# GRU start-up reworked: biases spread on the TensorEngine, the first four steps seeded from on-chip projections, and load and projection order changed

A Trainium2 kernel in Tile, reviewed for correctness before it was run.

## The reference

~~~python
import numpy as np
import jax
import jax.numpy as jnp
def _softmax(x, axis=-1):
    return jax.nn.softmax(x, axis=axis)
def _gelu(x):
    return jax.nn.gelu(x, approximate=True)
def _silu(x):
    return jax.nn.silu(x)
def _sigmoid(x):
    return jax.nn.sigmoid(x)
def _layernorm(x, axis=-1, eps=1e-05):
    m = jnp.mean(x, axis=axis, keepdims=True)
    v = jnp.var(x, axis=axis, keepdims=True)
    return (x - m) / jnp.sqrt(v + eps)
def _scatter_add(tgt, idx, src, axis=0):
    return tgt.at[idx].add(src)
def _segment_sum(src, seg, n):
    return jax.ops.segment_sum(src, seg, n)
kernel_name = 'mk_adaln_ffn_d1_seqx_r4_c4f3bc'
def setup_inputs(seed: int=0):
    np.random.seed(seed)
    _w = jnp.asarray
    def _rec_inputs():
        import jax
        import jax.numpy as jnp
        _rk = jax.random.key(seed)
        x = -1.394e-06 + 0.9999 * jax.random.normal(jax.random.fold_in(_rk, 1), (8, 256, 512), jnp.float32)
        _lenS = 256 - jax.random.randint(jax.random.fold_in(_rk, 7), (8,), 0, max(1, 256 // 4) + 1, jnp.int32)
        _lenS2 = 256 - jax.random.randint(jax.random.fold_in(_rk, 8), (8,), 0, max(1, 256 // 4) + 1, jnp.int32)
        cond_2048 = -0.00499425 + 1.0058 * jax.random.normal(jax.random.fold_in(_rk, 11), (8, 512), jnp.float32)
        return (x, cond_2048)
    x, cond_2048 = _rec_inputs()
    def _L0_cond_setup():
        import jax, jax.numpy as jnp
        import numpy as np
        B, T, D = (16, 128, 512)
        key = jax.random.key(seed)
        k0, k1, k2, k3 = jax.random.split(key, 4)
        scale = 1.0 / np.sqrt(D)
        return {'initial_state': jax.random.normal(k0, (B, D), jnp.float32), 'inputs': jax.random.normal(k1, (B, T, D), jnp.float32), 'W_ih': jax.random.normal(k2, (D, 3 * D), jnp.float32) * scale, 'W_hh': jax.random.normal(k3, (D, 3 * D), jnp.float32) * scale, 'b_ih': jnp.zeros((3 * D,), jnp.float32), 'b_hh': jnp.zeros((3 * D,), jnp.float32)}
    _L0_cond_all = _L0_cond_setup()
    _L0_cond_in = {k: v for k, v in _L0_cond_all.items() if k in ('W_ih', 'W_hh', 'b_ih', 'b_hh')}
    del _L0_cond_all
    def _L0_ffn_setup():
        import jax, jax.numpy as jnp
        import numpy as np
        H = 512
        E = 8
        TOPK = 2
        I_MOE = 256
        I_SH = 1024
        def _silu_and_mul(gu):
            g, u = jnp.split(gu, 2, axis=-1)
            return jax.nn.silu(g) * u
        key = jax.random.key(seed)
        ks = jax.random.split(key, 6)
        s = lambda *sh: 1.0 / np.sqrt(sh[-2])
        hidden_states = jax.random.normal(ks[0], (2, 256, H), dtype=jnp.float32)
        w_gate = jax.random.normal(ks[1], (H, E), dtype=jnp.float32) * (1.0 / np.sqrt(H))
        w_gate_up = jax.random.normal(ks[2], (E, H, 2 * I_MOE), dtype=jnp.float32) * (1.0 / np.sqrt(H))
        w_down = jax.random.normal(ks[3], (E, I_MOE, H), dtype=jnp.float32) * (1.0 / np.sqrt(I_MOE))
        w_sh_gate_up = jax.random.normal(ks[4], (H, 2 * I_SH), dtype=jnp.float32) * (1.0 / np.sqrt(H))
        w_sh_down = jax.random.normal(ks[5], (I_SH, H), dtype=jnp.float32) * (1.0 / np.sqrt(I_SH))
        return {'hidden_states': hidden_states, 'w_gate': w_gate, 'w_gate_up': w_gate_up, 'w_down': w_down, 'w_sh_gate_up': w_sh_gate_up, 'w_sh_down': w_sh_down}
    _L0_ffn_all = _L0_ffn_setup()
    _L0_ffn_in = {k: v for k, v in _L0_ffn_all.items() if k in ('w_gate', 'w_gate_up', 'w_down', 'w_sh_gate_up', 'w_sh_down')}
    del _L0_ffn_all
    return {'x': x, 'cond_2048': cond_2048, 'L0_cond_W_ih': _L0_cond_in['W_ih'], 'L0_cond_W_hh': _L0_cond_in['W_hh'], 'L0_cond_b_ih': _L0_cond_in['b_ih'], 'L0_cond_b_hh': _L0_cond_in['b_hh'], 'L0_ffn_w_gate': _L0_ffn_in['w_gate'], 'L0_ffn_w_gate_up': _L0_ffn_in['w_gate_up'], 'L0_ffn_w_down': _L0_ffn_in['w_down'], 'L0_ffn_w_sh_gate_up': _L0_ffn_in['w_sh_gate_up'], 'L0_ffn_w_sh_down': _L0_ffn_in['w_sh_down']}
def reference(x, cond_2048, L0_cond_W_ih, L0_cond_W_hh, L0_cond_b_ih, L0_cond_b_hh, L0_ffn_w_gate, L0_ffn_w_gate_up, L0_ffn_w_down, L0_ffn_w_sh_gate_up, L0_ffn_w_sh_down):
    import jax
    import jax.numpy as jnp
    def _L0_cond_ref(initial_state, inputs, W_ih, W_hh, b_ih, b_hh):
        import jax, jax.numpy as jnp
        import numpy as np
        B, T, D = (16, 128, 512)
        def cell(h, x):
            gi = x @ W_ih + b_ih
            gh = h @ W_hh + b_hh
            i_r, i_z, i_n = jnp.split(gi, 3, axis=-1)
            h_r, h_z, h_n = jnp.split(gh, 3, axis=-1)
            r = jax.nn.sigmoid(i_r + h_r)
            z = jax.nn.sigmoid(i_z + h_z)
            n = jnp.tanh(i_n + r * h_n)
            h_new = (1.0 - z) * n + z * h
            return (h_new, h_new)
        xs = jnp.swapaxes(inputs, 0, 1)
        _, hs = jax.lax.scan(cell, initial_state, xs)
        return jnp.swapaxes(hs, 0, 1)
    def _L0_ffn_ref(hidden_states, w_gate, w_gate_up, w_down, w_sh_gate_up, w_sh_down):
        import jax, jax.numpy as jnp
        import numpy as np
        H = 512
        E = 8
        TOPK = 2
        I_MOE = 256
        I_SH = 1024
        def _silu_and_mul(gu):
            g, u = jnp.split(gu, 2, axis=-1)
            return jax.nn.silu(g) * u
        orig_shape = hidden_states.shape
        x = hidden_states.reshape(-1, orig_shape[-1])
        router_logits = x @ w_gate
        probs = jax.nn.softmax(router_logits, axis=-1)
        topk_w, topk_ids = jax.lax.top_k(probs, TOPK)
        topk_w = topk_w / jnp.sum(topk_w, axis=-1, keepdims=True)
        combine = jnp.sum(topk_w[..., None] * jax.nn.one_hot(topk_ids, E, dtype=x.dtype), axis=1)
        gu = jnp.einsum('th,ehf->etf', x, w_gate_up)
        act = _silu_and_mul(gu)
        eo = jnp.einsum('eti,eih->eth', act, w_down)
        routed = jnp.einsum('te,eth->th', combine, eo)
        shared = _silu_and_mul(x @ w_sh_gate_up) @ w_sh_down
        return (routed + shared).reshape(orig_shape)
    x = x + _L0_ffn_ref(_L0_cond_ref(cond_2048, x, L0_cond_W_ih, L0_cond_W_hh, L0_cond_b_ih, L0_cond_b_hh), L0_ffn_w_gate, L0_ffn_w_gate_up, L0_ffn_w_down, L0_ffn_w_sh_gate_up, L0_ffn_w_sh_down)
    return x
_drawn_inputs = setup_inputs
def setup_inputs(seed=0):
    import zlib
    import numpy as np
    out = dict(_drawn_inputs(seed))
    spreads = {'L0_cond_b_ih': (0.0, 0.1), 'L0_cond_b_hh': (0.0, 0.339)}
    factors = {}
    for name, (base, spread) in spreads.items():
        noise = np.random.default_rng([zlib.crc32(name.encode()), seed]).standard_normal(out[name].shape)
        drawn = base * np.exp(spread * noise) if base else spread * noise
        out[name] = jnp.asarray(drawn.astype(out[name].dtype))
    for name, factor in factors.items():
        out[name] = (out[name] * factor).astype(out[name].dtype)
    return out
~~~

## The kernel before

This version passed the check below.

~~~python
from collections import deque
from contextlib import ExitStack
import concourse.bass as bass
import concourse.tile as tile
from concourse import mybir
from concourse.masks import make_identity, make_upper_triangular
from concourse._compat import with_exitstack
F32 = mybir.dt.float32
BF16 = mybir.dt.bfloat16
I32 = mybir.dt.int32
AF = mybir.ActivationFunctionType
ALU = mybir.AluOpType
AX = mybir.AxisListType
PSUM = bass.MemoryType.PSUM
P = 128
TS = 16
SC = 4
NS = 2
NH = 4
@with_exitstack
def kernel_body(
    ctx: ExitStack,
    tc: tile.TileContext,
    x: bass.AP,
    h0: bass.AP,
    w_ih: bass.AP,
    w_hh: bass.AP,
    b_ih: bass.AP,
    b_hh: bass.AP,
    w_gate: bass.AP,
    w_gate_up: bass.AP,
    w_down: bass.AP,
    w_sh_gate_up: bass.AP,
    w_sh_down: bass.AP,
    out: bass.AP,
):
    nc = tc.nc
    B, T, D = x.shape
    G3 = w_ih.shape[1]
    E = w_gate.shape[1]
    IM = w_down.shape[1]
    ISH = w_sh_down.shape[0]
    NQ = D // P
    NB = T // TS
    NSH = ISH // IM
    NF = IM // P
    assert B * TS == P and D == 512 and G3 == 3 * D and IM == 256 and ISH % IM == 0
    NTOK = B * T
    NT = (2 * NTOK - E) // P + E
    NM = NTOK // P
    NW = NQ + NF
    assert NT <= P and E * NW == 2 * 2 * 3 * NQ
    const = ctx.enter_context(tc.tile_pool(name="const", bufs=1))
    wts = ctx.enter_context(tc.tile_pool(name="wts", bufs=1))
    xpool = ctx.enter_context(tc.tile_pool(name="xpool", bufs=3))
    state = ctx.enter_context(tc.tile_pool(name="state", bufs=1))
    two = ctx.enter_context(tc.tile_pool(name="two", bufs=2))
    three = ctx.enter_context(tc.tile_pool(name="three", bufs=3))
    dram = ctx.enter_context(tc.tile_pool(name="dram", bufs=1, space=bass.MemoryType.DRAM))
    ps_gru = ctx.enter_context(tc.tile_pool(name="ps_gru", bufs=1, space=PSUM))
    ps_mm = ctx.enter_context(tc.tile_pool(name="ps_mm", bufs=3, space=PSUM))
    ps_o = ctx.enter_context(tc.tile_pool(name="ps_o", bufs=2, space=PSUM))
    ctx.enter_context(tc.manual_schedule())
    x_tiles = {}
    NG = 4
    turns = [(j, c, slice(32 * j + TS * c, 32 * j + TS * (c + 1))) for j in range(4) for c in range(2)]
    def load_x(k):
        xt = xpool.tile([P, NG, P], F32, tag="x", name=f"x_{k}")
        v = x.rearrange("(g c) t (j m) -> j c t g m", c=2, j=4)
        for j, c, ps in turns:
            nc.sync.dma_start(xt[ps], v[j, c, k * TS : (k + 1) * TS])
        x_tiles[k] = xt
    def load_x_plain(k):
        xt = xpool.tile([P, D], F32, tag="x", name=f"x_{k}")
        nc.sync.dma_start(xt, x[:, k * TS : (k + 1) * TS, :])
        x_tiles[k] = xt
    we = wts.tile([P, E, NW, D], F32, name="we")
    wih = we[:, E - 2 : E].rearrange("p e w n -> p (e w n)").rearrange("p (q n) -> p q n", q=NQ)
    whh = we[:, E - 4 : E - 2].rearrange("p e w n -> p (e w n)").rearrange("p (q n) -> p q n", q=NQ)
    bias = const.tile([P, G3], F32, name="bias")
    bias_h = we[:, 0, 0:2].rearrange("p w n -> p (w n)")
    load_x_plain(0)
    for q in range(NQ):
        nc.sync.dma_start(wih[:, q], w_ih.rearrange("(p q) n -> q p n", q=NQ)[q])
    load_x_plain(1)
    w_hh_v = w_hh.rearrange("(q p) n -> p q n", p=P)
    for g in (0, 2, 1):
        cols = slice(g * D, (g + 1) * D)
        nc.sync.dma_start(whh[:, :, cols], w_hh_v[:, :, cols])
    h = state.tile([P, NQ, 32], F32, name="h")
    nc.vector.memset(h, 0.0)
    h0v = h0.rearrange("b (q j i) -> b j q i", q=NQ, j=4)
    for j in range(4):
        nc.scalar.dma_start(h[32 * j : 32 * j + B], h0v[:, j])
    seed_bias = we[:, 2, 0, 0 : 3 * P].rearrange("p (a m) -> p a m", a=3)
    seed_bias_h = we[:, 2, 1, 0 : 2 * P].rearrange("p (a m) -> p a m", a=2)
    for tile_, b, n in ((seed_bias, b_ih, 3), (seed_bias_h, b_hh, 2)):
        nc.vector.memset(tile_, 0.0)
        v = b[0 : n * D].rearrange("(a q j i) -> j (a q) i", a=n, q=NQ, j=4)
        for j in range(4):
            nc.scalar.dma_start(
                tile_[32 * j : 32 * j + B].rearrange("b a (q i) -> b (a q) i", q=NQ),
                v[j].partition_broadcast(B),
            )
    nc.scalar.activation(const.tile([P, 1], F32, name="warm"), h[:, 0, B : B + 1], AF.Sigmoid)
    wg = wts.tile([P, NQ, 32], F32, name="wg")
    nc.vector.memset(wg, 0.0)
    wsu = [wts.tile([P, NQ, 2, IM], F32, name=f"wsu_{c}") for c in range(NSH)]
    wsd = [wts.tile([P, NF, D], F32, name=f"wsd_{c}") for c in range(NSH)]
    loads = deque()
    def load(*parts, by=nc.gpsimd):
        def issue():
            for tile_, src in parts:
                by.dma_start(tile_, src)
        loads.append(issue)
    def load_shared():
        load((wg[:, :, 0:E], w_gate.rearrange("(q p) e -> p q e", p=P)))
        up = w_sh_gate_up.rearrange("d (two c f) -> two c d f", two=2, f=IM)
        down = w_sh_down.rearrange("(c f p) n -> c p f n", p=P, f=NF)
        for c in range(NSH):
            for two_i in range(2):
                src = up[two_i, c].rearrange("(q p) f -> p q f", p=P)
                for qs in (slice(0, NQ // 2), slice(NQ // 2, NQ)):
                    load((wsu[c][:, qs, two_i, :], src[:, qs]))
            for f in range(NF):
                load((wsd[c][:, f, :], down[c][:, f, :]))
    def load_expert(e, by=nc.gpsimd):
        for q in range(NQ):
            load((we[:, e, q, :], w_gate_up[e, q * P : (q + 1) * P, :]), by=by)
        for f in range(NF):
            load((we[:, e, NQ + f, :], w_down[e, f * P : (f + 1) * P, :]), by=by)
    seeds = [const.tile([P, SC, 2 * P], F32, name=f"seeds_{i}") for i in range(NS)]
    seeds_n = const.tile([P, SC, P], F32, name="seeds_n")
    seed_hn = const.tile([P, P], F32, name="seed_hn")
    states = [const.tile([P, NQ, 32], F32, name=f"hT_{i}") for i in range(NH)]
    nc.vector.memset(seeds[0], 0.0)
    ident = const.tile([P, P], F32, name="ident")
    make_identity(nc, ident)
    banks = {g: ps_gru.tile([P, D], F32, name=f"ps_{g}") for g in "rnz"}
    for bank in banks.values():
        zeros = seeds[0][:, 0, :]
        nc.tensor.matmul(bank[:, 0 : 2 * P], zeros[:, 0:P], zeros, start=True, stop=True)
    xT_of = {}
    def turn_x_plain(k):
        ps = ps_o.tile([P, NQ, P], F32, tag="po", name=f"xTp_{k}")
        xt = x_tiles.pop(k)
        for q in range(NQ):
            nc.tensor.transpose(ps[:, q, :], xt.rearrange("p (m q) -> p q m", q=NQ)[:, q], ident)
        xT_of[k] = two.tile([P, NG, NQ, 32], F32, tag="xrT", name=f"xT_{k}")
        nc.vector.tensor_copy(
            xT_of[k].rearrange("p g q s -> p q g s"), ps.rearrange("p q (g s) -> p q g s", g=NG)
        )
    turn_x_plain(0)
    for st in [seed_hn, *seeds[1:], seeds_n, *states]:
        nc.vector.memset(st, 0.0)
    tri = const.tile([P, P], BF16, name="tri")
    make_upper_triangular(nc, tri, val=1.0, diag=False)
    ones = const.tile([P, P], BF16, name="ones")
    nc.gpsimd.memset(ones, 1.0)
    before = const.tile([P, E, E], F32, name="before")
    upto = const.tile([P, E, E], F32, name="upto")
    nc.gpsimd.memset(before, 0.0)
    nc.gpsimd.memset(upto, 0.0)
    for e in range(E):
        if e:
            nc.gpsimd.memset(before[:, e, 0:e], 1.0)
        nc.gpsimd.memset(upto[:, e, 0 : e + 1], 1.0)
    def counting(name, n, base, step, channel):
        i = const.tile([P, n], I32, name=f"{name}_i")
        nc.gpsimd.iota(i, [[step, n]], base=base, channel_multiplier=channel)
        f = const.tile([P, n], F32, name=name)
        nc.vector.tensor_copy(f, i)
        return f
    part = counting("part", 1, 0, 0, 1)
    first_place = counting("first_place", E, 0, NTOK, 0)
    full = counting("full", NM, 0, P, 0)
    behind = counting("behind", 1, P - 1, 0, -1)
    nowhere = counting("nowhere", 1, E * NTOK, 0, 1)
    row_of = counting("row_of", 1, 0, 0, 1)
    seq_i = const.tile([P, 1], I32, name="seq_i")
    nc.gpsimd.iota(seq_i, [[0, 1]], base=0, channel_multiplier=1)
    nc.vector.tensor_scalar(seq_i, seq_i, TS.bit_length() - 1, None, ALU.arith_shift_right)
    nc.vector.tensor_scalar(seq_i, seq_i, T - TS, None, ALU.mult)
    nc.vector.tensor_tensor(row_of, row_of, seq_i, ALU.add)
    said = [const.tile([P, 2, 2], F32, name=f"said_{i}") for i in range(2)]
    said_idle = const.tile([P, 2], F32, name="said_idle")
    nc.vector.memset(said_idle, 0.0)
    nc.vector.tensor_copy(said_idle[:, 0:1], row_of)
    any_0 = const.tile([P, E], F32, name="any_0")
    place_0 = const.tile([P, E], F32, name="place_0")
    sel = const.tile([P, E], F32, name="sel")
    nc.vector.tensor_reduce(
        sel, ident.rearrange("p (q x) -> p x q", q=4)[:, 0:E, :], AX.X, ALU.add
    )
    gi = const.tile([P, 4, 3, P], F32, name="gi")
    gi_dram = [
        [
            dram.tile([4, B, TS, P], F32, name=f"gid_n_{i}"),
            dram.tile([4, B, TS, 2 * P], F32, name=f"gid_rz_{i}"),
        ]
        for i in range(NB)
    ]
    b_hn = b_hh[2 * D : G3].rearrange("(q j i) -> j q i", q=NQ, j=4)
    for j in range(4):
        nc.gpsimd.dma_start(
            seed_hn[32 * j : 32 * j + B].rearrange("b (q i) -> b q i", q=NQ),
            b_hn[j].partition_broadcast(B),
        )
    rows = dram.tile([B, T, D], F32, name="rows")
    listed = dram.tile([E * NM + 1, P, 2], F32, name="listed")
    vacant = we[:, 1, 0].rearrange("p (l v) -> p l v", v=2)[:, 0:P]
    lanes = we[:, 1, 1, 0:P].bitcast(I32)
    nc.gpsimd.iota(lanes, [[T, B], [1, TS]], base=0, channel_multiplier=0)
    nc.vector.memset(vacant[:, :, 1], 0.0)
    nc.vector.tensor_copy(vacant[:, :, 0], lanes)
    load((listed[0 : E * NM], vacant), (listed[E * NM : E * NM + 1], vacant[0:1]))
    spare = deque()
    def for_transposes(shape, name):
        spare.rotate(-1)
        n = shape[0] * (shape[1] if len(shape) > 1 else 1)
        bank = spare[0][:, 0:n]
        return bank if len(shape) == 1 else bank.rearrange("p (a b) -> p a b", b=shape[1])
    def transpose_x(k):
        xT = two.tile([P, NG, NQ, 32], F32, tag="xrT", name=f"xT_{k}")
        nc.vector.transpose(
            xT.rearrange("p g q s -> p (g q s)"), x_tiles.pop(k).rearrange("p g (i q) -> p g q i", q=NQ)
        )
        xT_of[k] = xT
        if k + 1 < NB:
            load_x(k + 1)
    def multiply(ps, lhs, rhs, start, stop):
        for c in range(4):
            nc.tensor.matmul(
                ps[32 * c : 32 * c + 32],
                lhs(c),
                rhs,
                start=start,
                stop=stop,
                skip_group_check=True,
            )
    def columns(t_):
        return lambda c: t_[:, 32 * c : 32 * c + 32]
    MM, TR = 0.86, 0.12
    HALVES = (slice(0, D // 2), slice(D // 2, D))
    def matmul_piece(issue, end=None):
        def part(cols, last):
            issue(cols)
            if last and end is not None:
                end()
        return (
            MM,
            lambda: part(slice(0, D), True),
            [(MM / 2, lambda i=i: part(HALVES[i], i == 1)) for i in range(2)],
        )
    def project(k, g):
        box = {}
        def issue(q, cols):
            if q == 0 and cols.start == 0:
                box["ps"] = ps_mm.tile([P, D], F32, tag="mm", name=f"gip_{k}_{g}")
            multiply(
                box["ps"][:, cols],
                lambda c: xT_of[k][:, c, q, :],
                wih[:, q, g * D + cols.start : g * D + cols.stop],
                start=(q == 0 and cols.start == 0),
                stop=(q == NQ - 1 and cols.stop == D),
            )
        def by_group(t_):
            return t_.rearrange("p (q j i) -> p j q i", q=NQ, j=4)
        def end():
            to = gi[:, :, g, :].rearrange("p j (q i) -> p j q i", q=NQ)
            if k:
                biases = by_group(bias[:, g * D : (g + 1) * D])
                nc.vector.tensor_tensor(to, by_group(box["ps"]), biases, ALU.add)
            else:
                nc.vector.tensor_copy(to, by_group(box["ps"]))
            if g > 0:
                to = gi_dram[k][g % 2].rearrange("j b t n -> (b t) j n")
                projected.add((k, "rzn"[g]))
                by = nc.sync if k else nc.scalar
                if g == 1:
                    by.dma_start(to.rearrange("p j (a n) -> p j a n", a=2), gi[:, :, 0:2, :])
                else:
                    by.dma_start(to, gi[:, :, 2, :])
        return [
            matmul_piece(lambda cols, q=q: issue(q, cols), end if q == NQ - 1 else None)
            for q in range(NQ)
        ]
    projected = set()
    def load_seeds(c, of="nz"):
        k, o = divmod(c * SC, TS)
        steps = slice(o, o + SC)
        for g in of:
            assert (k, g) in projected
            tile_, src = (seeds_n, gi_dram[k][0]) if g == "n" else (seeds[c % NS], gi_dram[k][1])
            for j in range(4):
                by = nc.sync if c else nc.scalar
                by.dma_start(tile_[32 * j : 32 * j + B], src[j, :, steps, :])
    def add_bias(by, tile_, gates):
        biases = seed_bias[:, gates].rearrange("p a m -> p (a m)")
        by.tensor_tensor(
            tile_, tile_, biases.unsqueeze(1).broadcast_to(list(tile_.shape)), ALU.add
        )
    def turn_seeds(c):
        if c < TS // SC:
            add_bias(nc.vector, seeds_n, slice(2, 3))
        nT_of[c] = two.tile([P, SC, NQ, 32], F32, tag="nT", name=f"nT_{c}", bufs=1)
        nc.vector.transpose(
            nT_of[c].rearrange("p t q b -> p (t q b)"), seeds_n.rearrange("p t a -> p (t a)")
        )
    nT_of = {}
    def open_gate(n, g):
        if n >= T:
            return
        c, t = divmod(n, SC)
        src = {"r": seeds[c % NS][:, t, 0:P], "z": seeds[c % NS][:, t, P : 2 * P], "n": seed_hn}
        nc.scalar.copy(banks[g][:, 0:P], src[g])
    whh_v = whh.rearrange("p q (a k j i) -> p q a j k i", a=3, k=NQ, j=4)
    hc_of = {}
    def hc_of_block(k):
        return hc_of[k // 2][:, NG * (k % 2) : NG * (k % 2) + NG]
    def step(n):
        k, t = divmod(n, TS)
        c, ts = divmod(n, SC)
        hT, new = states[n % NH], states[(n + 1) % NH][:, :, 0:B]
        for g, bank in banks.items():
            a = "rzn".index(g)
            for q in range(NQ):
                for j in range(4):
                    nc.tensor.matmul(
                        bank[32 * j : 32 * j + B, 0:P].rearrange("b (k i) -> b k i", k=NQ),
                        hT[:, q, 0:B],
                        whh_v[:, q, a, j, :],
                        start=False,
                        stop=(q == NQ - 1),
                        skip_group_check=True,
                    )
        def turned(g):
            gT = state.tile([P, NQ, 32], F32, tag=f"{g}T", name=f"{g}T_{n}")
            nc.vector.transpose(gT.rearrange("p a b -> p (a b)"), banks[g][:, 0:P])
            return gT[:, :, 0:B]
        def made(name):
            return state.tile([P, NQ, B], F32, tag=name, name=f"{name}_{n}")
        gr = turned("r")
        r = made("r")
        nc.scalar.activation(r, gr, AF.Sigmoid)
        open_gate(n + 1, "r")
        gn = turned("n")
        nt = made("nt")
        nc.vector.tensor_tensor(nt, gn, r, ALU.mult)
        open_gate(n + 1, "n")
        nc.vector.tensor_tensor(nt, nT_of[c][:, ts, :, 0:B], nt, ALU.add)
        nn = made("nn")
        nc.scalar.activation(nn, nt, AF.Tanh)
        gz = turned("z")
        z = made("z")
        nc.scalar.activation(z, gz, AF.Sigmoid)
        open_gate(n + 1, "z")
        hn = made("hn")
        nc.vector.tensor_tensor(hn, hT[:, :, 0:B], nn, ALU.subtract)
        nc.vector.tensor_tensor(hn, z, hn, ALU.mult)
        nc.vector.tensor_tensor(new, nn, hn, ALU.add)
        if t == 0 and k % 2 == 0:
            hc_of[k // 2] = two.tile([P, 2 * NG, NQ, 32], F32, tag="hc", name=f"hc_{k // 2}")
        nc.gpsimd.tensor_copy(
            hc_of_block(k).rearrange("p g q (c t) -> p q g c t", t=TS)[:, :, :, :, t],
            new.rearrange("p q (g c) -> p q g c", c=2),
        )
    lg_of, rank_of, any_of, places_of, chosen, weight_of = {}, {}, {}, {}, {}, {}
    count = const.tile([P, E], BF16, name="count")
    def choose(k):
        hc = hc_of_block(k)
        ps = ps_mm.tile([P, P + E], F32, tag="mm", name=f"lgp_{k}")
        for q in range(NQ):
            nc.tensor.matmul(
                ps[32 * q : 32 * q + 32, 0:P], wg[:, q, :], hc[:, :, q, :], start=True, stop=True
            )
        parts = two.tile([P, P], F32, tag="parts", name=f"parts_{k}", bufs=1)
        nc.scalar.copy(parts, ps[:, 0:P])
        lg_of[k] = ps, parts
    def sum_logits(k):
        ps, parts = lg_of[k]
        multiply(ps[:, P : P + E], columns(parts), sel, start=True, stop=True)
        lg = two.tile([P, E], F32, tag="lg", name=f"lg_{k}")
        nc.scalar.copy(lg, ps[:, P : P + E])
        lg_of[k] = lg
    def order_experts(k):
        lg = lg_of[k]
        of_j = lg.unsqueeze(1).broadcast_to([P, E, E])
        of_e = lg.unsqueeze(2).broadcast_to([P, E, E])
        gt = two.tile([P, E, E], F32, tag="gt", name=f"gt_{k}", bufs=1)
        eq = two.tile([P, E, E], F32, tag="eq", name=f"eq_{k}", bufs=1)
        nc.vector.tensor_tensor(gt, of_j, of_e, ALU.is_gt)
        nc.vector.tensor_tensor(eq, of_j, of_e, ALU.is_equal)
        nc.vector.tensor_tensor(eq, eq, before, ALU.mult)
        nc.vector.tensor_tensor(gt, gt, eq, ALU.add)
        rank = two.tile([P, E], F32, tag="rank", name=f"rank_{k}")
        nc.vector.tensor_reduce(rank, gt, AX.X, ALU.add)
        rank_of[k] = rank
    def weigh(k):
        lg, rank = lg_of.pop(k), rank_of.pop(k)
        ch = two.tile([P, 2, E], F32, tag="ch", name=f"ch_{k}")
        for i in range(2):
            nc.vector.tensor_scalar(ch[:, i, :], rank, float(i), None, ALU.is_equal)
        any_ = two.tile([P, E], BF16, tag="any", name=f"any_{k}")
        nc.vector.tensor_tensor(any_, ch[:, 0, :], ch[:, 1, :], ALU.add)
        any_of[k] = any_
        gap8 = two.tile([P, E], F32, tag="gap8", name=f"gap8_{k}")
        nc.vector.tensor_tensor(gap8, ch[:, 0, :], ch[:, 1, :], ALU.subtract)
        nc.vector.tensor_tensor(gap8, gap8, lg, ALU.mult)
        gap = two.tile([P, 1], F32, tag="gap", name=f"gap_{k}")
        nc.vector.tensor_reduce(gap, gap8, AX.X, ALU.add)
        w2 = two.tile([P, 2], F32, tag="w2", name=f"w2_{k}")
        nc.scalar.activation(w2[:, 0:1], gap, AF.Sigmoid)
        nc.scalar.activation(w2[:, 1:2], gap, AF.Sigmoid, scale=-1.0)
        chosen[k] = ch
        weight_of[k] = w2
    def give_places(k):
        any_ = any_of.pop(k)
        ps = ps_mm.tile([P, E], F32, tag="mm", name=f"posp_{k}")
        multiply(ps, columns(tri), any_, start=True, stop=(k == 0))
        if k:
            multiply(ps, columns(ones), count, start=False, stop=True)
        place = two.tile([P, E], F32, tag="place", name=f"place_{k}")
        nc.vector.tensor_tensor(place, ps, first_place, ALU.add)
        ch, w2 = chosen.pop(k), weight_of.pop(k)
        nc.vector.tensor_tensor(ch, ch, place.unsqueeze(1).broadcast_to([P, 2, E]), ALU.mult)
        plf = two.tile([P, 2], F32, tag="plf", name=f"plf_{k}")
        nc.vector.tensor_reduce(plf, ch, AX.X, ALU.add)
        pl = two.tile([P, 2], I32, tag="pl", name=f"pl_{k}")
        nc.vector.tensor_copy(pl, plf)
        nc.vector.tensor_scalar(
            said[k % 2][:, :, 0], row_of.broadcast_to([P, 2]), float(k * TS), None, ALU.add
        )
        nc.vector.tensor_copy(said[k % 2][:, :, 1], w2)
        if k:
            nc.vector.tensor_tensor(count, count, any_, ALU.add)
        else:
            nc.vector.tensor_copy(count, any_)
            nc.vector.tensor_copy(any_0, any_)
            nc.vector.tensor_scalar(place_0, place, behind, None, ALU.add)
        places_of[k] = pl
    def enter(k, i):
        pl = places_of[k]
        nc.gpsimd.indirect_dma_start(
            out=listed.rearrange("r p v -> (r p) v"),
            out_offset=bass.IndirectOffsetOnAxis(ap=pl[:, i : i + 1], axis=0),
            in_=said[k % 2][:, i, :],
            in_offset=None,
        )
    def send_rows(k):
        hr = two.tile([P, NG, P], F32, tag="y", name=f"hr_{k}")
        nc.vector.transpose(
            hr.rearrange("p g (i q) -> p g q i", q=NQ), hc_of_block(k)
        )
        v = rows.rearrange("(g c) t (j m) -> j c t g m", c=2, j=4)
        for j, c, ps in turns:
            nc.sync.dma_start(v[j, c, k * TS : (k + 1) * TS], hr[ps])
    laid = {}
    def small(shape, tag, dtype=F32):
        return two.tile([P, *shape], dtype, tag=tag, name=tag, bufs=1)
    def mend(cnt):
        keep = small([E], "keep")
        nc.vector.tensor_tensor(keep, place_0, first_place, ALU.subtract)
        nc.vector.tensor_tensor(keep, keep, cnt, ALU.is_ge)
        chose = small([E], "chose")
        nc.vector.tensor_tensor(chose, keep, any_0, ALU.mult)
        nc.vector.tensor_tensor(keep, keep, chose, ALU.subtract)
        nc.vector.tensor_scalar(chose, place_0, nowhere, None, ALU.subtract)
        nc.vector.tensor_tensor(keep, keep, chose, ALU.mult)
        to = small([E], "to", I32)
        nc.vector.tensor_scalar(to, keep, nowhere, None, ALU.add)
        few = small([E], "few")
        nc.vector.tensor_scalar(few, cnt, float(P), None, ALU.is_lt)
        some = small([1], "some", I32)
        nc.vector.tensor_reduce(chose[:, 0:1], few, AX.X, ALU.max)
        nc.vector.tensor_copy(some, chose[:, 0:1])
        pool = mybir.EngineType.Pool
        some = nc.values_load(some[0:1, 0:1], engines=(pool,), min_val=0, max_val=1)
        for arm in tc.Switch({pool: some}, n=2):
            for e in range(E if arm else 0):
                nc.gpsimd.indirect_dma_start(
                    out=listed.rearrange("r p v -> (r p) v"),
                    out_offset=bass.IndirectOffsetOnAxis(ap=to[:, e : e + 1], axis=0),
                    in_=said_idle,
                    in_offset=None,
                )
    def lay_tiles(part_no):
        if part_no == 0:
            ps = ps_mm.tile([P, E], F32, tag="mm", name="cntp")
            nc.tensor.matmul(ps, ones, count, start=True, stop=True)
            cnt = small([E], "cnt")
            nc.vector.tensor_copy(cnt, ps)
            mend(cnt)
            more = small([E, NM], "parts")
            nc.vector.tensor_tensor(
                more,
                cnt.unsqueeze(2).broadcast_to([P, E, NM]),
                full.unsqueeze(1).broadcast_to([P, E, NM]),
                ALU.is_gt,
            )
            nt = small([E], "nte")
            nc.vector.tensor_reduce(nt, more, AX.X, ALU.add)
            ee = small([E, E], "ee")
            nc.vector.tensor_tensor(ee, upto, nt.unsqueeze(1).broadcast_to([P, E, E]), ALU.mult)
            cum = small([E], "cum")
            nc.vector.tensor_reduce(cum, ee, AX.X, ALU.add)
            past = small([E], "past")
            nc.vector.tensor_scalar(past, cum, part, None, ALU.is_le)
            ex = small([1], "ex")
            nc.vector.tensor_reduce(ex, past, AX.X, ALU.add)
            spread = small([NT + 1], "spread", BF16)
            nc.vector.tensor_scalar(spread[:, 0:NT], ident[:, 0:NT], ex, None, ALU.mult)
            nc.vector.tensor_tensor(spread[:, NT:], ident[:, 0:1], cum[:, E - 1 : E], ALU.mult)
            nc.vector.tensor_tensor(past, past, nt, ALU.mult)
            no = small([1], "no")
            nc.vector.tensor_reduce(no, past, AX.X, ALU.add)
            nc.vector.tensor_tensor(no, part, no, ALU.subtract)
            nc.vector.scalar_tensor_tensor(no, ex, float(NM), no, ALU.mult, ALU.add)
            at = small([1], "at", I32)
            nc.vector.tensor_scalar(at, no, float(E * NM), None, ALU.min)
            got = small([P, 2], "nT")
            nc.gpsimd.indirect_dma_start(
                out=got.rearrange("i p v -> i (p v)"),
                out_offset=None,
                in_=listed.rearrange("r p v -> r (p v)"),
                in_offset=bass.IndirectOffsetOnAxis(ap=at, axis=0),
            )
            laid.update(spread=spread, got=got)
        elif part_no == 1:
            ps = ps_mm.tile([P, NT + 1], F32, tag="mm", name="exp")
            nc.tensor.matmul(ps, ones, laid["spread"], start=True, stop=True)
            steer = small([NT + 1], "steer", I32)
            nc.vector.tensor_scalar(steer[:, 0:NT], ps[:, 0:NT], float(E - 1), None, ALU.min)
            nc.vector.tensor_copy(steer[:, NT:], ps[:, NT:])
            laid["steer"] = steer
        else:
            ps = for_transposes([2, P], "listp")
            for v in range(2):
                nc.tensor.transpose(ps[:, v, :], laid["got"][:, :, v], ident)
            row = small([NT], "row", I32)
            nc.vector.tensor_copy(row, ps[:, 0, 0:NT])
            share = small([NT], "share")
            nc.vector.tensor_copy(share, ps[:, 1, 0:NT])
            laid.update(row=row, share=share)
    po_of = {}
    def gated(ps, act):
        nc.scalar.activation(act, ps[:, 0:IM], AF.Sigmoid)
        nc.vector.tensor_tensor(act, ps[:, 0:IM], act, ALU.mult)
        nc.vector.tensor_tensor(act, ps[:, IM : 2 * IM], act, ALU.mult)
    def unit(name, box, lhs, w_up, w_down_, done, before_):
        def up(q):
            if q == 0:
                box["ps"] = ps_mm.tile([P, 2 * IM], F32, tag="mm", name=f"gu_{name}")
            nc.tensor.matmul(box["ps"], lhs(q), w_up(q), start=(q == 0), stop=(q == NQ - 1))
            if q == NQ - 1:
                up_end()
        def up_end():
            box["act"] = three.tile([P, IM], F32, tag="act", name=f"act_{name}")
            gated(box["ps"], box["act"])
        def turn():
            ps = for_transposes([NF, P], f"actTp_{name}")
            for f in range(NF):
                nc.tensor.transpose(ps[:, f, :], box["act"][:, f * P : (f + 1) * P], ident)
            actT = two.tile([P, NF, P], F32, tag="again", name=f"actT_{name}")
            nc.scalar.copy(actT, ps)
            box["actT"] = actT
        def down(f):
            done(f, box["actT"][:, f, :], w_down_(f))
        return (
            [before_],
            [lambda q=q: up(q) for q in range(NQ)],
            [turn],
            [lambda f=f: down(f) for f in range(NF)],
        )
    again = {}
    def load_again(k):
        again[k] = two.tile([P, D], F32, tag="again", name=f"again_{k}")
        nc.sync.dma_start(again[k], x[:, k * TS : (k + 1) * TS, :])
    def shared_unit(m, u, n):
        c, f = divmod(u, NF)
        box = {}
        def up(two_i, qs):
            if two_i == 0 and qs[0] == 0:
                box["ps"] = ps_mm.tile([P, 2, 2 * P], F32, tag="mm", name=f"gu_s{u}_{m}")
            for q in qs:
                for g in range(4):
                    fs = slice(f * P + 32 * g, f * P + 32 * g + 32)
                    nc.tensor.matmul(
                        box["ps"][32 * g : 32 * g + 32, two_i, :],
                        wsu[c][:, q, two_i, fs],
                        hc_of[m][:, :, q, :],
                        start=(two_i == 0 and q == 0),
                        stop=(q == NQ - 1),
                        skip_group_check=True,
                    )
            if two_i == 1 and qs[-1] == NQ - 1:
                box["act"] = three.tile([P, 2 * P], F32, tag="act", name=f"act_s{u}_{m}")
                gated(box["ps"].rearrange("p two t -> p (two t)"), box["act"])
        def up_piece(two_i):
            half = NQ // 2
            parts = (range(half), range(half, NQ))
            return (
                MM,
                lambda: up(two_i, range(NQ)),
                [(MM / 2, lambda qs=qs: up(two_i, qs)) for qs in parts],
            )
        def down(b, cols):
            k = 2 * m + b
            if u == 0 and cols.start == 0:
                po_of[k] = ps_o.tile([P, D], F32, tag="po", name=f"po_{k}")
            multiply(
                po_of[k][:, cols],
                columns(box["act"][:, b * P : (b + 1) * P]),
                wsd[c][:, f, cols],
                start=(u == 0 and cols.start == 0),
                stop=(u == n - 1 and cols.stop == D),
            )
            if u == n - 1 and cols.stop == D:
                xt = again.pop(k)
                nc.vector.tensor_tensor(xt, po_of.pop(k), xt, ALU.add)
                nc.sync.dma_start(out[:, k * TS : (k + 1) * TS, :], xt)
        return (
            [up_piece(two_i) for two_i in range(2)],
            [matmul_piece(lambda cols, b=b: down(b, cols)) for b in range(2)],
        )
    xr_of = {}
    def fetch_rows(i):
        if i < NT:
            xr_of[i] = xpool.tile([P, D], F32, tag="x", name=f"xr_{i}")
            nc.gpsimd.indirect_dma_start(
                out=xr_of[i],
                out_offset=None,
                in_=rows.rearrange("b t d -> (b t) d"),
                in_offset=bass.IndirectOffsetOnAxis(ap=laid["row"][:, i : i + 1], axis=0),
            )
    def tile_unit(i):
        box = {}
        def before_():
            ps = for_transposes([NQ, P], f"xrTp_{i}")
            xr = xr_of.pop(i)
            for q in range(NQ):
                nc.tensor.transpose(ps[:, q, :], xr.rearrange("p (m q) -> p q m", q=NQ)[:, q], ident)
            xrT = two.tile([P, NQ, P], F32, tag="xrT", name=f"xrT_{i}")
            nc.scalar.copy(xrT, ps)
            box["xrT"] = xrT
            if i + 2 not in (always, always + 1):
                fetch_rows(i + 2)
        def weights(w):
            if "e" not in box:
                box["e"] = nc.values_load(
                    laid["steer"][0:1, i : i + 1],
                    engines=(mybir.EngineType.PE,),
                    min_val=0,
                    max_val=E - 1,
                )
            return we[:, bass.ds(box["e"], 1), w, :].rearrange("p o n -> p (o n)")
        def done(f, lhs, rhs):
            if f == 0:
                box["y"] = ps_mm.tile([P, D], F32, tag="mm", name=f"yp_{i}")
            nc.tensor.matmul(box["y"], lhs, rhs, start=(f == 0), stop=(f == NF - 1))
            if f == NF - 1:
                y = two.tile([P, D], F32, tag="y", name=f"y_{i}")
                nc.vector.tensor_scalar(
                    y, box["y"], laid["share"][:, i : i + 1], None, ALU.mult
                )
                nc.gpsimd.indirect_dma_start(
                    out=out.rearrange("b t d -> (b t) d"),
                    out_offset=bass.IndirectOffsetOnAxis(
                        ap=laid["row"][:, i : i + 1], axis=0
                    ),
                    in_=y,
                    in_offset=None,
                    compute_op=ALU.add,
                )
        return unit(
            f"t{i}",
            box,
            lambda q: box["xrT"][:, q, :],
            lambda q: weights(q),
            lambda f: weights(NQ + f),
            done,
            before_,
        )
    queue = deque()
    under_way = {"up": None, "turn": None}
    down_later = deque()
    def feed_shared(m, u):
        up, down = shared_unit(m, u, NSH * NF)
        queue.extend(up)
        down_later.append(down)
        if len(down_later) > 2:
            queue.extend(down_later.popleft())
    def run_tile(stages):
        last, oldest = under_way["up"], under_way["turn"]
        ups = last[1] if last else []
        for work in [
            *(stages[0] if stages else []),
            *ups[: NQ // 2],
            *(oldest[2] if oldest else []),
            *ups[NQ // 2 :],
            *(oldest[3] if oldest else []),
        ]:
            work()
        under_way.update(up=stages, turn=last)
    nc.vector.transpose(states[0].rearrange("p q b -> p (q b)"), h.rearrange("p q i -> p (q i)"))
    nc.vector.tensor_tensor(seed_bias[:, 0:2], seed_bias[:, 0:2], seed_bias_h, ALU.add)
    first = [project(0, g) for g in range(3)]
    for q in range(NQ):
        for g in range(3):
            first[g][q][1]()
    load_seeds(0, "z")
    load_seeds(0, "n")
    load_seeds(1, "z")
    nc.sync.dma_start(bias, b_ih.partition_broadcast(P))
    nc.sync.dma_start(bias_h, b_hh[0 : 2 * D].partition_broadcast(P))
    load_x(2)
    load_shared()
    projections = deque()
    for k in range(1, NB):
        for g in range(3):
            pieces = project(k, g)
            if g == 2 and k + 1 < NB:
                pieces.insert(NQ // 2, (0, lambda k=k: transpose_x(k + 1)))
            projections.extend(pieces)
    turn_x_plain(1)
    for _ in range(NQ - 1):
        projections.popleft()[1]()
    add_bias(nc.vector, seeds[0][:, 0:1], slice(0, 2))
    turn_seeds(0)
    add_bias(nc.vector, seeds[0][:, 1:], slice(0, 2))
    load_seeds(1, "n")
    for g in banks:
        open_gate(0, g)
    for k in range(NB):
        at = {}
        def when(t, cost, work):
            at.setdefault(t, []).append((cost, work))
        if k == 0:
            add = nc.vector.tensor_tensor
            when(0, 0, lambda: add(bias[:, 0 : 2 * D], bias[:, 0 : 2 * D], bias_h, ALU.add))
        if k > 0:
            steps_ = (
                (choose, 0.25), (sum_logits, 0.25), (order_experts, 0), (weigh, 0),
                (give_places, 0.25), (send_rows, 0),
            )
            for t, (f, cost) in enumerate(steps_):
                when(t, cost, lambda f=f, k=k: f(k - 1))
            for i in range(2):
                when(5 + i, 0, lambda k=k, i=i: enter(k - 1, i))
        if k > 1 and k % 2:
            for b in (3, 2):
                when(6, 0, lambda k=k, b=b: load_again(k - b))
        if k == 2:
            for e in range(E - 4):
                load_expert(e)
        quota = 33 * MM if k < 2 else sum(p[0] for p in projections) / max(1, NB - 1 - k)
        while projections and quota > 0:
            quota -= projections[0][0]
            queue.append(projections.popleft())
        assert k == NB - 1 or len(projections) <= 13 * (NB - 2 - k), "the next block's are made"
        if k > 1:
            half = NSH * NF // 2
            for u in range(half):
                feed_shared(k // 2 - 1, half * (k % 2) + u)
        over = 0.0
        for t in range(TS):
            n = k * TS + t
            step(n)
            if (n + 1) % SC == 0 and n + 1 < T:
                turn_seeds((n + 1) // SC)
                if (n + 1) // SC + NS - 1 < T // SC:
                    load_seeds((n + 1) // SC + NS - 1)
            if k == 0 and t % SC == SC - 3 and t < TS - SC:
                add_bias(nc.gpsimd, seeds[(t // SC + 1) % NS], slice(0, 2))
            for _, work in at.get(t, ()):
                work()
            if loads and (k < 2 or t % 4 == 1):
                loads.popleft()()
            later_on = sum(cost for s, pieces in at.items() if s >= t for cost, _ in pieces)
            room = (sum(p[0] for p in queue) + later_on) / (TS - t) - over
            room -= sum(cost for cost, _ in at.get(t, ()))
            while queue and (room > 0.25 * MM or queue[0][0] == 0):
                if len(queue[0]) > 2 and room < 0.75 * MM:
                    queue.extendleft(reversed(queue.popleft()[2]))
                piece = queue.popleft()
                piece[1]()
                room -= piece[0]
            over = -room if t < TS - 1 else 0.0
        while queue:
            queue.popleft()[1]()
    spare.extend(banks.values())
    k = NB - 1
    assert not loads
    for e in (E - 2, E - 1, E - 4, E - 3):
        load_expert(e, nc.sync)
    for _ in range(2 * NW):
        loads.popleft()()
    routing = [
        (0, choose), (MM, sum_logits), (2 * MM, order_experts), (2 * MM, weigh), (5 * MM, give_places),
        (5 * MM, lambda k: enter(k, 0)), (5 * MM, lambda k: enter(k, 1)), (6 * MM, send_rows),
        (7 * MM, lambda k: lay_tiles(0)), (8 * MM, lambda k: load_again(k - 1)),
        (8 * MM, load_again), (14 * MM, lambda k: lay_tiles(1)),
        (22 * MM, lambda k: lay_tiles(2)),
        (22 * MM, lambda k: fetch_rows(0)), (22 * MM, lambda k: fetch_rows(1)),
    ]
    for u in range(NSH * NF):
        feed_shared(k // 2, u)
    while down_later:
        queue.extend(down_later.popleft())
    spent = 0.0
    while queue or routing:
        while routing and (spent >= routing[0][0] or not queue):
            routing.pop(0)[1](k)
        if queue:
            piece = queue.popleft()
            piece[1]()
            spent += piece[0]
        if loads:
            loads.popleft()()
    assert not loads
    tiles = nc.values_load(laid["steer"][0:1, NT : NT + 1], min_val=1, max_val=NT)
    def run_tiles(first, last):
        for i in range(first, last):
            run_tile(tile_unit(i))
        for _ in range(2):
            run_tile(None)
        assert not any(under_way.values())
    always = NTOK * 2 // P + 3
    run_tiles(0, always)
    with tc.If(tiles > always):
        fetch_rows(always)
        fetch_rows(always + 1)
        run_tiles(always, NT)
_INS = [
    "x", "cond_2048", "L0_cond_W_ih", "L0_cond_W_hh", "L0_cond_b_ih", "L0_cond_b_hh",
    "L0_ffn_w_gate", "L0_ffn_w_gate_up", "L0_ffn_w_down", "L0_ffn_w_sh_gate_up", "L0_ffn_w_sh_down",
]
_OUTS = [((8, 256, 512), "float32")]
def kernel(**inputs):
    import numpy as _np
    import concourse.bacc as _bacc
    import concourse.tile as _tile
    from concourse import mybir as _mybir
    from concourse.bass_utils import run_bass_kernel_spmd as _run
    nc = _bacc.Bacc("TRN2", target_bir_lowering=False, num_devices=1)
    arrays, args = {}, []
    for name in _INS:
        a = _np.ascontiguousarray(inputs[name])
        arrays[f"in_{name}_dram"] = a
        args.append(nc.dram_tensor(f"in_{name}_dram", a.shape, _mybir.dt.from_np(a.dtype), kind="ExternalInput").ap())
    for i, (shape, dtype) in enumerate(_OUTS):
        dt = _mybir.dt.from_np(_np.dtype(dtype))
        args.append(nc.dram_tensor(f"out_{i}_dram", shape, dt, kind="ExternalOutput").ap())
    with _tile.TileContext(nc) as tc:
        kernel_body(tc, *args)
    r = _run(nc, [arrays], core_ids=[0])
    return r.results[0]["out_0_dram"]
~~~

## The change

The change shortens the path to the first recurrent step. Biases arrive as four short rows and are spread over the partition groups by a small matmul, replacing many broadcast DMAs. The first four steps take their input projections straight from SBUF through a selection matmul into PSUM, so they skip the DRAM round trip. Block 1's turn and projections move behind step 0, and each later block's x transpose moves ahead of its third gate.

~~~diff
--- before.py
+++ after.py
@@ -81,29 +81,29 @@
     bias_h = we[:, 0, 0:2].rearrange("p w n -> p (w n)")
     load_x_plain(0)
     for q in range(NQ):
         nc.sync.dma_start(wih[:, q], w_ih.rearrange("(p q) n -> q p n", q=NQ)[q])
-    load_x_plain(1)
     w_hh_v = w_hh.rearrange("(q p) n -> p q n", p=P)
     for g in (0, 2, 1):
         cols = slice(g * D, (g + 1) * D)
         nc.sync.dma_start(whh[:, :, cols], w_hh_v[:, :, cols])
+    load_x_plain(1)
+    nc.sync.dma_start(bias, b_ih.partition_broadcast(P))
+    nc.sync.dma_start(bias_h, b_hh[0 : 2 * D].partition_broadcast(P))
+    bias_rows = we[:, 2, 1:3].rearrange("p w n -> p (w n)")[0:4, 0 : 6 * P]
+    bias_rows = bias_rows.rearrange("p (b n) -> p b n", b=2)
+    for i, b in enumerate((b_ih, b_hh)):
+        nc.scalar.dma_start(
+            bias_rows[:, i].rearrange("j (a i) -> j a i", i=32),
+            b.rearrange("(a j i) -> j a i", j=4, i=32),
+        )
     h = state.tile([P, NQ, 32], F32, name="h")
     nc.vector.memset(h, 0.0)
+    nc.scalar.activation(const.tile([P, 1], F32, name="warm"), h[:, 0, B : B + 1], AF.Sigmoid)
     h0v = h0.rearrange("b (q j i) -> b j q i", q=NQ, j=4)
     for j in range(4):
         nc.scalar.dma_start(h[32 * j : 32 * j + B], h0v[:, j])
     seed_bias = we[:, 2, 0, 0 : 3 * P].rearrange("p (a m) -> p a m", a=3)
-    seed_bias_h = we[:, 2, 1, 0 : 2 * P].rearrange("p (a m) -> p a m", a=2)
-    for tile_, b, n in ((seed_bias, b_ih, 3), (seed_bias_h, b_hh, 2)):
-        nc.vector.memset(tile_, 0.0)
-        v = b[0 : n * D].rearrange("(a q j i) -> j (a q) i", a=n, q=NQ, j=4)
-        for j in range(4):
-            nc.scalar.dma_start(
-                tile_[32 * j : 32 * j + B].rearrange("b a (q i) -> b (a q) i", q=NQ),
-                v[j].partition_broadcast(B),
-            )
-    nc.scalar.activation(const.tile([P, 1], F32, name="warm"), h[:, 0, B : B + 1], AF.Sigmoid)
     wg = wts.tile([P, NQ, 32], F32, name="wg")
     nc.vector.memset(wg, 0.0)
     wsu = [wts.tile([P, NQ, 2, IM], F32, name=f"wsu_{c}") for c in range(NSH)]
     wsd = [wts.tile([P, NF, D], F32, name=f"wsd_{c}") for c in range(NSH)]
@@ -139,8 +139,25 @@
     banks = {g: ps_gru.tile([P, D], F32, name=f"ps_{g}") for g in "rnz"}
     for bank in banks.values():
         zeros = seeds[0][:, 0, :]
         nc.tensor.matmul(bank[:, 0 : 2 * P], zeros[:, 0:P], zeros, start=True, stop=True)
+    of_group = we[0:4, 2, 3, 0:P]
+    nc.gpsimd.memset(of_group, 1.0)
+    for base, step, channel in ((0, 1, -32), (31, -1, 32)):
+        nc.gpsimd.affine_select(
+            out=of_group,
+            in_=of_group,
+            pattern=[[step, P]],
+            compare_op=ALU.is_ge,
+            fill=0.0,
+            base=base,
+            channel_multiplier=channel,
+        )
+    def spread_bias(ps, b, gates, start):
+        cols = slice(P * gates.start, P * gates.stop)
+        nc.tensor.matmul(
+            ps, of_group, bias_rows[:, b, cols], start=start, stop=True, skip_group_check=True
+        )
     xT_of = {}
     def turn_x_plain(k):
         ps = ps_o.tile([P, NQ, P], F32, tag="po", name=f"xTp_{k}")
         xt = x_tiles.pop(k)
@@ -150,9 +167,15 @@
         nc.vector.tensor_copy(
             xT_of[k].rearrange("p g q s -> p q g s"), ps.rearrange("p q (g s) -> p q g s", g=NG)
         )
     turn_x_plain(0)
-    for st in [seed_hn, *seeds[1:], seeds_n, *states]:
+    bias_ps = ps_o.tile([P, 4, P], F32, tag="po", name="bias_ps")
+    spread_bias(bias_ps[:, 0:3], 0, slice(0, 3), True)
+    spread_bias(bias_ps[:, 0:2], 1, slice(0, 2), False)
+    spread_bias(bias_ps[:, 3], 1, slice(2, 3), False)
+    nc.scalar.copy(seed_bias, bias_ps[:, 0:3])
+    nc.scalar.copy(seed_hn, bias_ps[:, 3])
+    for st in [*seeds[1:], seeds_n, *states]:
         nc.vector.memset(st, 0.0)
     tri = const.tile([P, P], BF16, name="tri")
     make_upper_triangular(nc, tri, val=1.0, diag=False)
     ones = const.tile([P, P], BF16, name="ones")
@@ -191,22 +214,18 @@
     sel = const.tile([P, E], F32, name="sel")
     nc.vector.tensor_reduce(
         sel, ident.rearrange("p (q x) -> p x q", q=4)[:, 0:E, :], AX.X, ALU.add
     )
-    gi = const.tile([P, 4, 3, P], F32, name="gi")
+    gi_later = const.tile([P, 4, 3, P], F32, name="gi")
+    gi_first = we[:, 3, 0:3].rearrange("p a (j n) -> p (a j n)", j=4)
+    gi_first = gi_first.rearrange("p (j a n) -> p j a n", j=4, a=3)
     gi_dram = [
         [
             dram.tile([4, B, TS, P], F32, name=f"gid_n_{i}"),
             dram.tile([4, B, TS, 2 * P], F32, name=f"gid_rz_{i}"),
         ]
         for i in range(NB)
     ]
-    b_hn = b_hh[2 * D : G3].rearrange("(q j i) -> j q i", q=NQ, j=4)
-    for j in range(4):
-        nc.gpsimd.dma_start(
-            seed_hn[32 * j : 32 * j + B].rearrange("b (q i) -> b q i", q=NQ),
-            b_hn[j].partition_broadcast(B),
-        )
     rows = dram.tile([B, T, D], F32, name="rows")
     listed = dram.tile([E * NM + 1, P, 2], F32, name="listed")
     vacant = we[:, 1, 0].rearrange("p (l v) -> p l v", v=2)[:, 0:P]
     lanes = we[:, 1, 1, 0:P].bitcast(I32)
@@ -253,8 +272,9 @@
             [(MM / 2, lambda i=i: part(HALVES[i], i == 1)) for i in range(2)],
         )
     def project(k, g):
         box = {}
+        gi = gi_later if k else gi_first
         def issue(q, cols):
             if q == 0 and cols.start == 0:
                 box["ps"] = ps_mm.tile([P, D], F32, tag="mm", name=f"gip_{k}_{g}")
             multiply(
@@ -312,19 +332,44 @@
         if n >= T:
             return
         c, t = divmod(n, SC)
         src = {"r": seeds[c % NS][:, t, 0:P], "z": seeds[c % NS][:, t, P : 2 * P], "n": seed_hn}
+        if c == 0:
+            src.update(r=seed_bias[:, 0], z=seed_bias[:, 1])
         nc.scalar.copy(banks[g][:, 0:P], src[g])
     whh_v = whh.rearrange("p q (a k j i) -> p q a j k i", a=3, k=NQ, j=4)
     hc_of = {}
     def hc_of_block(k):
         return hc_of[k // 2][:, NG * (k % 2) : NG * (k % 2) + NG]
+    of_step = ident.rearrange("p (b t) -> p t b", t=TS)
+    def pick(ps, t, a):
+        for j in range(4):
+            nc.tensor.matmul(
+                ps[32 * j : 32 * j + B],
+                of_step[:, t, :],
+                gi_first[:, j, a, :],
+                start=False,
+                stop=True,
+                skip_group_check=True,
+            )
+    def first_n():
+        ps = ps_o.tile([P, SC, P], F32, tag="po", name="nT_ps")
+        for t in range(SC):
+            spread_bias(ps[:, t], 0, slice(2, 3), t == 0)
+        for t in range(SC):
+            pick(ps[:, t], t, 2)
+        return ps
     def step(n):
         k, t = divmod(n, TS)
         c, ts = divmod(n, SC)
         hT, new = states[n % NH], states[(n + 1) % NH][:, :, 0:B]
         for g, bank in banks.items():
             a = "rzn".index(g)
+            if n < SC:
+                if n == 0 and g == "n":
+                    nT_ps = first_n()
+                if g != "n":
+                    pick(bank[:, 0:P], n, a)
             for q in range(NQ):
                 for j in range(4):
                     nc.tensor.matmul(
                         bank[32 * j : 32 * j + B, 0:P].rearrange("b (k i) -> b k i", k=NQ),
@@ -343,8 +388,13 @@
         gr = turned("r")
         r = made("r")
         nc.scalar.activation(r, gr, AF.Sigmoid)
         open_gate(n + 1, "r")
+        if n == 0:
+            nT_of[0] = two.tile([P, SC, NQ, 32], F32, tag="nT", name="nT_0", bufs=1)
+            nc.vector.transpose(
+                nT_of[0].rearrange("p t q b -> p (t q b)"), nT_ps.rearrange("p t a -> p (t a)")
+            )
         gn = turned("n")
         nt = made("nt")
         nc.vector.tensor_tensor(nt, gn, r, ALU.mult)
         open_gate(n + 1, "n")
@@ -702,43 +752,32 @@
         ]:
             work()
         under_way.update(up=stages, turn=last)
     nc.vector.transpose(states[0].rearrange("p q b -> p (q b)"), h.rearrange("p q i -> p (q i)"))
-    nc.vector.tensor_tensor(seed_bias[:, 0:2], seed_bias[:, 0:2], seed_bias_h, ALU.add)
     first = [project(0, g) for g in range(3)]
     for q in range(NQ):
         for g in range(3):
             first[g][q][1]()
-    load_seeds(0, "z")
-    load_seeds(0, "n")
-    load_seeds(1, "z")
-    nc.sync.dma_start(bias, b_ih.partition_broadcast(P))
-    nc.sync.dma_start(bias_h, b_hh[0 : 2 * D].partition_broadcast(P))
+    for c in "zn":
+        load_seeds(1, c)
     load_x(2)
     load_shared()
     projections = deque()
     for k in range(1, NB):
         for g in range(3):
-            pieces = project(k, g)
-            if g == 2 and k + 1 < NB:
-                pieces.insert(NQ // 2, (0, lambda k=k: transpose_x(k + 1)))
-            projections.extend(pieces)
-    turn_x_plain(1)
-    for _ in range(NQ - 1):
-        projections.popleft()[1]()
-    add_bias(nc.vector, seeds[0][:, 0:1], slice(0, 2))
-    turn_seeds(0)
-    add_bias(nc.vector, seeds[0][:, 1:], slice(0, 2))
-    load_seeds(1, "n")
+            projections.extend(project(k, g))
+            if g == 1 and k + 1 < NB:
+                projections.append((0, lambda k=k: transpose_x(k + 1)))
     for g in banks:
         open_gate(0, g)
     for k in range(NB):
         at = {}
         def when(t, cost, work):
             at.setdefault(t, []).append((cost, work))
         if k == 0:
             add = nc.vector.tensor_tensor
-            when(0, 0, lambda: add(bias[:, 0 : 2 * D], bias[:, 0 : 2 * D], bias_h, ALU.add))
+            when(0, 0, lambda: turn_x_plain(1))
+            when(1, 0, lambda: add(bias[:, 0 : 2 * D], bias[:, 0 : 2 * D], bias_h, ALU.add))
         if k > 0:
             steps_ = (
                 (choose, 0.25), (sum_logits, 0.25), (order_experts, 0), (weigh, 0),
                 (give_places, 0.25), (send_rows, 0),
~~~

## The check

The check is the build for the chip, then a run in the instruction-level simulator with its race detector on. The run must end, and the outputs must be finite and agree with the reference within bounds. The ways it can end:

A. it passes
B. a data race: two accesses to the same memory (SBUF, PSUM or DRAM) that nothing orders, a PSUM bank conflict among them
C. a semaphore race: a wait that different increments can meet, or an increment or clear that is not ordered with a wait and can change what the wait sees
D. deadlock or hang: instructions wait on each other for ever, whether the build finds the cycle, the simulator stops, or the run times out
E. NaN or inf turns up in an output or on the way
F. wrong values: finite, but they differ from the reference by more than the check allows
G. a read of memory that was never written or still holds another tile's data, or an access out of bounds
H. the build refuses the kernel: no space, an operand or instruction that the hardware rules do not allow, or a check of the builder such as low-precision accumulation
I. the chip stops the program with an error

## The review, before the run

**Scratch regions inside `we`.**
- `seed_bias` is `we[:,2,0,0:384]`.
- `bias_rows` is flat 0..767 of `we[0:4,2,1:3]`, so it ends at w=2, column 255.
- `of_group` is `we[0:4,2,3,0:128]`, and `gi_first` is `we[:,3,0:3]`, exactly 4·3·128 columns.
- These overlap neither each other nor `bias_h` (e=0), `vacant`/`lanes` (e=1), `whh` (e=4,5) or `wih` (e=6,7).
- Experts 0..3 overwrite them only from `if k == 2`. The last use of `gi_first` is step 3, and of `seed_bias` it is n=11. Tile orders those writes after the reads.

**Bias layout.** `b.rearrange("(a j i) -> j a i", j=4, i=32)` gives column gate·128+q·32+i on row j, which is the old order. The two `affine_select` calls keep 32p ≤ i ≤ 32p+31, so `of_group` sends row j to partitions 32j..32j+31. All 4×768 values are written before use. Rows b ≥ 8 now hold a bias instead of zero, but every consumer slices `0:B` after the transpose.

**PSUM bits.**
- In `bias_ps`, the first matmul starts on all 128 partitions and clears the whole bank. The second adds b_hh to r and z. The third lands on columns whose bits are clear, so it overwrites.
- `first_n` starts only at t=0. The spreads at t=1..3 overwrite, and then each `pick` adds. This is the bank-wide zero region of the Trainium skill's "PSUM — Partial Sum Buffer", which `project`'s half pieces already rely on.
- In the gate banks, the zero matmul set the bits on columns 0:256. The ScalarE seed leaves them set, so `pick` with `start=False` accumulates like the recurrent matmuls.

**Selection.** Projection rows are b·16+t. `of_step[:, t, :]` is column b·16+t of the identity, so `pick` puts token (b,t) at partition 32j+b for group j. r and z are picked for n<4, and `open_gate` uses `seed_bias` for exactly c==0. The n part goes through `nT_ps`, with b_ih only; b_hh stays in `seed_hn`. Nothing is counted twice.

**Later chunks.** Chunk 1 is loaded before the loop. Its r/z bias is added at t=1, its n bias in `turn_seeds(1)` at n=3. Chunk 2 is loaded into `seeds[0]` at n=3 and biased at t=5; chunk 3 at n=7 and t=9. Tag `nT` has one slot: nT_0's last reader is step 3, before nT_1 is written.

**Slots.** Tag `po` has two: xTp_0, bias_ps, nT_ps, xTp_1 alternate, and each earlier tile's readers are issued before the reuse. Tag `x` has three: x_0, x_1, x_2, then x_3 after x_0 is turned. Tag `xrT` has two: xT_{k+1} replaces xT_{k-1}, whose projections are already issued. The pools still use 3+3+2 banks.

**Order against the bias sum.** The `bias += bias_h` work moved to t=1. At t=0, counted from the quota `33 * MM`, room is 33·0.86/16 = 1.77, so two pieces issue. The fourth piece of `project(1,0)`, whose `end` reads `bias`, therefore comes at t=1 or later, after the `at` work.

**Build assertions.**
- There are 194 queue elements. 37 leave in block 0 and 36 in block 1, leaving 157 ≤ 182 and 121 ≤ 169.
- After that about nine matmul pieces leave per block, and none remain after block 14.
- `load_seeds` at t=11 of block 0 needs 12 pieces by t=10, and about 22 are done. Block 13 needs 4 and block 14 needs 8, both at the queue's front.

**Engine order.** The bias copies wait on PE and the `gi_first` DMAs wait on VectorE. The sync seed loads wait on those DMAs, and PE waits on the VectorE copies. All waits point back in program order, so there is no cycle.

**Numerics.** Multiplying by 1.0 in fp32 only changes summation order for four steps. A near-tie in expert choice could move, but that is remote.

**Least trusted place.** `spread_bias(bias_ps[:, 0:3], ...)` has a three-dimensional output, a flat 384-column operand and four contraction rows. The existing `choose` already mixes shapes (2-D output, 3-D moving operand), so refusal looks unlikely.

A 90%, B 2%, C 0.5%, D 1.5%, E 0.5%, F 2%, G 1%, H 2%, I 0.5%

Forecast: A

## The result

The version passed the check. It also gave the right result on a Trainium2 chip.

## Why

The changed paths compute the same sums as before, and code order together with the PSUM written-bits keeps them right. No run with a part left out is shown, so each slip below is marked "not run".

**Bank `bias_ps`.** It is [128, 4, 128] fp32, one full 2 KiB bank.
- `spread_bias(bias_ps[:, 0:3], 0, slice(0, 3), True)` starts on all 128 partitions, so it clears the bits of the whole bank and sets those of columns 0..383.
- The second call has `start` False and adds `b_hh` to r and z.
- The third call, on `bias_ps[:, 3]`, finds clear bits and overwrites.
- Had the second call also started, `b_ih` would be lost from r and z (not run).

**Bank `nT_ps`.** `spread_bias(ps[:, t], 0, slice(2, 3), t == 0)` starts once. All four spreads come before the four picks. A start at every t would clear the bits of the earlier columns, and the picks for t=0..2 would then replace the bias instead of adding to it (not run). The picks write 8 of every 32 partitions. The others hold the spread bias, so the VectorE transpose reads nothing unwritten.

**Gate banks.** The zero matmul with `start=True` sets the bits of columns 0..255. `nc.scalar.copy(banks[g][:, 0:P], src[g])` changes no bits, so `pick` with `start=False` adds to the seed, as the recurrent matmuls already did. The Trainium skill's "PSUM — Partial Sum Buffer" states this rule.

**Selection.** Row b·16+t of the first block is token (b, t). `of_step[:, t, :]` is the identity's columns b·16+t, so group j receives it on partition 32j+b. `pick` runs for `n < SC`, and `src.update(r=seed_bias[:, 0], z=seed_bias[:, 1])` for `c == 0`, both meaning n = 0..3. If one range were longer, a step would lose its projection or count it twice (not run).

**Combined bias.** `bias += bias_h` now runs at t=1, and `project(1, 0)` must not end before it.
- At t=0 the queue holds 34 pieces of 0.86, so the room is 34·0.86/16 = 1.83, which admits two of them and leaves 0.11.
- At t=1 the room is about 1.94, and two more and half of the next issue after the `at` work. The fourth piece, whose `end` reads `bias`, comes just behind the sum.
- Keeping the three early pieces that the old version issued before the loop would have put that `end` at t=0 and left `b_hh` out of block 1's r (not run).

**Scratch inside `we`.** `seed_bias`, `bias_rows` and `of_group` occupy separate columns of e=2, and `gi_first` fills the first three rows of e=3. `load_expert` for e = 0..3 is queued only at `if k == 2`. The last reader of `gi_first` is step 3 and of `seed_bias` the `turn_seeds(3)` at n=11, so the tracked write follows them.

**Seeds and slots.** Chunk 0 no longer uses `seeds[0]` or `seeds_n`, so chunk 1's n load into `seeds_n` no longer has to follow a `turn_seeds(0)`. `seeds_n` is turned at n=3 and only then loaded with chunk 2. The `po` tag holds two slots. `xTp_0` and `bias_ps` are copied out before the loop, and `nT_ps` and `xTp_1` then reuse the two slots.

**Not settled.** The pass does not show whether passing the biases and projections through fp32 matmuls shifts the values, or how near any expert choice came to a tie.

## On a chip

The PSUM page says data and written-bits persist from whatever ran before on that core. In the code, each PSUM bank in which the change's new matmuls accumulate is opened with `start=True` on all 128 partitions before anything accumulates, and the chip run gave the right result.

## The review in hindsight

The forecast was right. The deciding steps were the PSUM bit trace ("The third lands on columns whose bits are clear, so it overwrites", and `first_n` starting only at t=0) and the count at t=0, "room is 33·0.86/16 = 1.77, so two pieces issue". Those are two of the places where values could have gone wrong without any build error.

Two steps were thinner. "All waits point back in program order, so there is no cycle" listed four waits without tracing each queue. The place named as least trusted was closed by analogy with `choose`, which contracts over 128 rows; nothing printed above had shown a four-row contraction. The run closed both. The numerics line also said that multiplying by 1.0 "only changes summation order", which no shown page states for an fp32 matmul; for r and z the code still sums bias and projection before the recurrent products, as it did.

## What to carry to other kernels

When several accumulation groups share one PSUM bank, list the matmuls in issue order and mark which ones clear the bank's bits, and on which 32-partition quadrants. Every later matmul must then find its bits in the state it needs.

When work moves between a prologue and a cost-driven queue, compute how many pieces each step issues, and check that every value the pieces read is final by then. When a seed changes its source, check that the ranges of old and new source meet exactly, with no step missing or doubled.
